# A change to a kernel

A Trainium2 kernel in raw Bass. Each change is traced through the code before it is run; then its result is given, and at the end why.

## The inputs

The reference program's inputs, by name, type and shape:

~~~text
x: float32 [64, 128, 160]
ctx_2048: float32 [64, 77, 256]
fside_S_0: float32 [128]
L0_xattn_a1_wq: float32 [160, 1280]
L0_xattn_a1_wk: float32 [160, 1280]
L0_xattn_a1_wv: float32 [160, 1280]
L0_xattn_a1_wo: float32 [1280, 160]
L0_xattn_a1_bo: float32 [160]
L0_xattn_a2_wq: float32 [160, 1280]
L0_xattn_a2_wk: float32 [256, 1280]
L0_xattn_a2_wv: float32 [256, 1280]
L0_xattn_a2_wo: float32 [1280, 160]
L0_xattn_a2_bo: float32 [160]
L0_xattn_ff_w1: float32 [160, 1280]
L0_xattn_ff_b1: float32 [1280]
L0_xattn_ff_w2: float32 [640, 160]
L0_xattn_ff_b2: float32 [160]
L0_xattn_ln1_g: float32 [160]
L0_xattn_ln1_b: float32 [160]
L0_xattn_ln2_g: float32 [160]
L0_xattn_ln2_b: float32 [160]
L0_xattn_ln3_g: float32 [160]
L0_xattn_ln3_b: float32 [160]
L1_xattn_W_q: float32 [160, 160]
L1_xattn_W_k: float32 [256, 160]
L1_xattn_W_v: float32 [256, 160]
L1_xattn_W_k_ip: float32 [256, 160]
L1_xattn_W_v_ip: float32 [256, 160]
L1_xattn_W_out: float32 [160, 160]
L1_xattn_b_out: float32 [160]
~~~

## The kernel

This version passes the check below. Parts that the changes do not touch are left out, as marked.

~~~python
import concourse.bass as bass
from concourse import mybir
from contextlib import ExitStack
def xattn_program(nc: bass.Bass, D, out: bass.AP):
    fp32 = mybir.dt.float32
    f32r = mybir.dt.float32r
    ALU = mybir.AluOpType
    ACT = mybir.ActivationFunctionType
    AX = mybir.AxisListType.X
    x_dram, ctx_dram = D["x"], D["ctx_2048"]
    B, N, C = x_dram.shape
    T, E = ctx_dram.shape[1:]
    H, DH = 20, 64
    INNER = H * DH
    FF = 4 * C
    GB = 4
    GROUPS = B // GB
    NP = H // 2
    HB = GB // 2
    HT = HB * 128
    U0 = NP * 2
    M = C - 128
    NIP = 4
    TT = T - NIP
    TS = T + NIP + 1
    D1 = C // H
    GS = TT + NIP + 1
    GV = GS + 2 * D1
    W1 = 5
    SCALE0, SCALE1 = DH ** -0.5, D1 ** -0.5
    SEM_SCALE, EPS_LN, EPS_L2 = 0.5, 1e-5, 1e-12
    K0 = [N, T]
    NL0 = 2 * U0
    F = FF // 128
    STEP = 60
    L1_SLOT = [4, 5, 7, 8, 10, 11, 13, 14, 16, 17, 22, 24, 27, 30, 33, 37, 42, 47, 50, 53]
    LAST_L1_SLOT = list(range(4, 14)) + list(range(20, 30))
    L0_SLOT = [s for s in range(STEP) if s not in L1_SLOT]
    NORM_SLOT = {(0, 0): -12, (0, 1): 2, (1, 0): 27, (1, 1): 40, (2, 0): 52, (2, 1): 65, (3, 0): 60, (3, 1): 71}
    FF_SLOT = [55, 55, 56, 56, 57] + [68, 68, 69, 69, 70]
    Q1_SLOT = [62, 73]
    PREP_SLOT = [23, 31]
# ... lines 43 to 50 stand in the diff
            return ctx.enter_context(nc.sbuf_tensor(name, shape, dt))
        def split_weights(name, n):
            return (sb(name + "_hi", [128, n], f32r), sb(name + "_lo", [128, n], f32r),
# ... lines 54 to 59 left out
        w_o = [sb("w_o0", [128, NP, C]), sb("w_o1", [128, NP, C])]
# ... lines 61 to 74 left out
        ident = sb("ident", [128, 128])
# ... lines 76 to 78 left out
        own_head = small[0:H * NIP, :].rearrange("p (h d) -> p h d", d=D1)
        p_half = sb("p_half", [128, H])
        p_mhalf = sb("p_mhalf", [128, GB])
        xres = sb("xres", [128, 3, HB, C])
        x1 = sb("x1", [128, GB, C])
        shared = sb("shared", [128, HB, E])
        cin, gl = shared[0:TS, :, :], shared[:, :, :]
# ... lines 86 to 92 stand in the diff
        mv = sb("mv", [128, HB, 2])
# ... lines 94 to 108 stand in the diff
        vip_sb = spare[0:GB * NIP, 320:320 + C]
        ipTs = spare[0:H * NIP, 480:608]
        q1T = sb("q1T", [128, 2, 2, HT])
        vbd_sb = sb("vbd_sb", [H * NIP, 2, H, D1])
        gv = sb("gv", [TT, 2, NP, GV])
        sip = sb("sip", [128, 2, H, NIP])
        qq = sb("qq", [128, 2, H])
        rr = sb("rr", [128, 2, H])
        r20 = sb("r20", [128, 4, H])
        o1 = sb("o1", [128, 2, H, D1])
        sem4 = sb("sem4", [128, 2, H, NIP])
# ... lines 120 to 130 stand in the diff
        stage_used = sem("stage_used")
        plain_in = sem("plain_in")
        hi_done = sem("hi_done")
# ... lines 134 to 139 left out
            SPLITS.append(([(D[name][128:C, :], M * r, M * r + M) for r in range(4)], tiles[2][:, :], None, n))
        for name, tile in (("L0_xattn_a2_wk", w_kc), ("L0_xattn_a2_wv", w_vc),
                           ("L1_xattn_W_k", w_k1), ("L1_xattn_W_v", w_v1)):
# ... lines 143 to 149 stand in the diff
        PLAIN.append((w_2[:, :, :], D["L0_xattn_ff_w2"].rearrange("(p k) n -> k p n", k=128)))
        for w, t in (("L1_xattn_W_k_ip", w_kip), ("L1_xattn_W_v_ip", w_vip)):
            PLAIN.append((t[:, :, :], D[w].rearrange("(c k) n -> k c n", k=128)))
# ... lines 153 to 161 left out
        with nc.Block() as block:
            @block.sync
            def _(sp):
                count = [0, 0]
                for i, (parts, _, _, n) in enumerate(SPLITS):
                    if i >= 2:
                        sp.wait_ge(stage_used, i - 1)
                    for src, p0, p1 in parts:
                        sp.dma_start(stage[i % 2][p0:p1, 0:n], src).then_inc(stage_in[i % 2], 16)
            @block.scalar
            def _(act):
# ... lines 173 to 175 left out
                for i, (parts, hi, lo, n) in enumerate(SPLITS):
                    count[i % 2] += 16 * len(parts)
                    act.wait_ge(stage_in[i % 2], count[i % 2])
                    nc.scalar.activation(hi, stage[i % 2][:, 0:n], mybir.ActivationFunctionType.Copy)\
# ... lines 180 to 182 left out
            def _(dve):
                for i, (parts, hi, lo, n) in enumerate(SPLITS):
                    s = stage[i % 2]
                    dve.wait_ge(hi_done, i + 1)
                    if lo is not None:
                        nc.vector.tensor_tensor(lo, s[:, 0:n], hi.bitcast(fp32), ALU.subtract).then_inc(stage_used, 1)
                    else:
                        nc.vector.tensor_tensor(hi[M:2 * M], s[M:2 * M, 0:n], hi[M:2 * M].bitcast(fp32), ALU.subtract)
# ... lines 191 to 197 stand in the diff
            def _(pool):
                g = nc.gpsimd
# ... lines 200 to 207 left out
                done(g.memset(ident[:, :], 0.0))
                done(g.affine_select(out=ident[:, :], in_=ident[:, :], compare_op=ALU.not_equal, fill=1.0,
                                     base=0, pattern=[[-1, 128]], channel_multiplier=1))
                done(g.memset(is_ip[:, :], 1.0))
                done(g.affine_select(out=is_ip[:, :], in_=is_ip[:, :], compare_op=ALU.is_ge, fill=0.0,
                                     base=-T, pattern=[[0, 1]], channel_multiplier=1))
                done(g.tensor_scalar(not_ip[:, :], is_ip[:, :], -1.0, 1.0, ALU.mult, ALU.add))
                done(g.memset(own16, 1.0))
                done(g.affine_select(out=own16, in_=own16, compare_op=ALU.is_ge, fill=0.0,
                                     base=0, pattern=[[-D1, 16]], channel_multiplier=1))
                done(g.affine_select(out=own16, in_=own16, compare_op=ALU.is_ge, fill=0.0,
                                     base=D1 - 1, pattern=[[D1, 16]], channel_multiplier=-1))
                done(g.tensor_tensor(head_of_row[:, :], own16[:, 0:4], own16[:, 4:8], ALU.add))
                done(g.tensor_tensor(head_of_row[:, :], head_of_row[:, :], own16[:, 8:12], ALU.add))
                done(g.tensor_tensor(head_of_row[:, :], head_of_row[:, :], own16[:, 12:16], ALU.add))
                done(g.memset(own_head, 1.0))
                done(g.affine_select(out=own_head, in_=own_head, compare_op=ALU.is_ge, fill=0.0,
                                     base=0, pattern=[[-NIP, H], [0, D1]], channel_multiplier=1))
                done(g.affine_select(out=own_head, in_=own_head, compare_op=ALU.is_ge, fill=0.0,
                                     base=NIP - 1, pattern=[[NIP, H], [0, D1]], channel_multiplier=-1))
                pk = pick[:, :, :].rearrange("p b (h n) -> p b h n", n=NIP)
                done(g.memset(pick[:, :, :], 0.0))
                done(g.affine_select(out=pk, in_=pk, compare_op=ALU.not_equal, fill=1.0, base=0,
                                     pattern=[[-NIP, GB], [0, H], [-1, NIP]], channel_multiplier=1))
        names = ["x_in0", "x_in1", "x_in2", "c_in", "out_done0", "out_done1", "job_full",
# ... lines 233 to 239 stand in the diff
                 "qq_done", "n20_done", "d_chain", "tail_part", "sip_done", "sipe_done", "mask_done",
                 "ipT_done", "o1_done", "o1T_done", "y_done", "pool_own"]
        S = {n: sem(n) for n in names}
        def l1_slots(g):
            return L1_SLOT if g < GROUPS - 1 else LAST_L1_SLOT
        UNIT_AT = {}
        for g in range(GROUPS):
            for n, s in enumerate(L0_SLOT):
                UNIT_AT[STEP * g + s] = ("l0", g, n)
            for k, s in enumerate(l1_slots(g)):
                UNIT_AT[STEP * (g + 1) + s] = ("l1", g, k)
# ... lines 251 to 257 stand in the diff
        def slots(at):
            table = {}
# ... lines 260 to 262 left out
        NORMS = sorted((STEP * g + s, g, k, h) for g in range(GROUPS) for (k, h), s in NORM_SLOT.items())
# ... lines 264 to 266 left out
        preps_at = slots((STEP * g + PREP_SLOT[h], (g, h)) for g in range(GROUPS) for h in range(2))
        tails_at = slots((tail_slot(g, b) + d, (g, b, d)) for g in range(GROUPS) for b in range(GB) for d in range(-1, 9))
        def ctx1_slot(g, b):
            return STEP * g + (CTX1_SLOT if g < GROUPS - 1 else LAST_CTX1_SLOT)[b]
        def k1_slot(g, h, r):
            return STEP * g + (K1_SLOT if g < GROUPS - 1 else LAST_K1_SLOT)[h][r]
        late_at = slots(
            [(t + 1, ("v", u[1], u[2] // 2)) for t, u in UNIT_AT.items() if u[0] == "l0" and u[2] % 2 == 0]
            + [(t + (1 if k == 3 else 2), ("xT", g, k, h)) for t, g, k, h in NORMS]
            + [(STEP * g + Q1_SLOT[h], ("q1", g, h)) for g in range(GROUPS) for h in range(2)]
            + [(STEP * g + PREP_SLOT[h] + 1, ("cT", g, h)) for g in range(GROUPS) for h in range(2)]
            + [(tail_slot(g, b) + d, (kind, g, b)) for d, kind in ((5, "ipT"), (6, "ip"), (7, "oT1"), (8, "y"))
               for g in range(GROUPS) for b in range(GB)]
            + [(STEP * g + s + 1, ("down", g, i)) for g in range(GROUPS) for i, s in enumerate(FF_SLOT)]
            + [(STEP * g + s, ("ff", g, i)) for g in range(GROUPS) for i, s in enumerate(FF_SLOT)]
# ... lines 282 to 296 stand in the diff
        def bank(name):
            return PG[JOB[name] % len(PG)]
        def x_of(g, h):
            return xres[:, (2 * g + h) % 3, :, :]
        def block_of(g, n):
# ... lines 302 to 307 stand in the diff
                if g0 >= 0:
                    engine.wait_ge(S["pv_done"], PLACE[("l1", g0, W1 * b0 + W1 - 1)] + 1)
            @block.sync
            def _(sp):
                def load_context(g, h):
                    for rows, t0, t1 in ((slice(0, T), 0, T), (slice(T, T + NIP), TT, T)):
                        sp.dma_start(cin[rows, :, :], ctx_dram[GB * g + HB * h:GB * g + HB * h + HB, t0:t1, :]
                                     .rearrange("b t e -> t b e")).then_inc(S["c_in"], 16)
                def store(g, b):
                    sp.wait_ge(S["y_done"], GB * g + b + 1)
                    sp.dma_start(out[GB * g + b], x1[:, b, :]).then_inc(S[f"out_done{b // HB}"], 16)
                def load_x(g, h):
                    g0, h0 = divmod(2 * g + h - 3, 2)
                    if g0 >= 0:
                        sp.wait_ge(S["down_added"], NTH[("down", g0, F * h0)])
                    sp.dma_start(x_of(g, h), x_dram[GB * g + HB * h:GB * g + HB * h + HB].rearrange("b n c -> n b c"))\
# ... lines 324 to 326 left out
                for g in range(GROUPS + 1):
                    if g >= 2:
                        store(g - 2, 3)
                    if g < GROUPS:
                        if g >= 1:
                            sp.wait_ge(S["h_done"], NTH[("ff", g - 1, 2 * F - 1)])
# ... lines 333 to 337 left out
                    if g < GROUPS:
                        sp.wait_ge(S["job_full"], JOB[("cT", g, 0)] + 1)
# ... lines 340 to 349 left out
            def _(pe):
                mm = nc.tensor.matmul
                tr = nc.tensor.transpose
# ... lines 353 to 376 left out
                def wait_nT(g, k, h):
                    pe.wait_ge(S["nT_act"], NORM[(g, k, h)] + 1)
                    pe.wait_ge(S["nT_dve"], NORM[(g, k, h)] + 1)
                def job(name):
                    kind, g, i = name[0], name[1], name[-1]
                    if JOB[name] >= len(PG):
                        pe.wait_ge(*read_out(JOBS[JOB[name] - len(PG)]))
                    ps = bank(name)
                    if kind == "cT":
                        pe.wait_ge(S["c_dve"], HB * (2 * g + i + 1))
                        for c in range(2):
                            for b in range(HB):
                                last = tr(ps[:, TS * (HB * c + b):TS * (HB * c + b + 1)],
                                          cin[:, b, 128 * c:128 * c + 128], ident[0:TS, 0:TS])
                    elif kind == "xT":
                        pe.wait_ge(S["nx_done"], NORM[name[1:]] + 1)
                        for part in range(2):
                            for b in range(HB):
                                last = tr(ps[:, HT * part + 128 * b:HT * part + 128 * b + 128],
                                          nx[:, b, 128 * part:128 * part + 128], ident[:, :])
                    elif kind == "qk":
                        a, h, p = i // U0, i // NP % 2, i % NP
                        if p == 0:
                            wait_nT(g, a, h)
                            if a == 1:
                                pe.wait_ge(S["cT_act"], 2 * g + h + 1)
                                pe.wait_ge(S["cT_dve"], 2 * g + h + 1)
                        rows160(ps[:, 0:HT], w_q[a], 128 * p, h)
                        if a == 0:
# ... lines 406 to 415 stand in the diff
                            o = ps[0:K0[a], 256 * b:256 * b + 256]
                            if a == 0:
                                last = rows160_out(o, w_v0, 128 * p, 256, h, b)
                            else:
                                last = ctx_rows(o, w_vc, 128 * p, 256, HB * h + b, T)
                    elif kind == "ff":
# ... lines 422 to 424 left out
                        rows160(ps[:, 0:HT], w_1, FF + 128 * t, 2)
                        last = rows160(ps[:, HT:2 * HT], w_1, 128 * t, 2)
                    elif kind == "down":
                        pe.wait_ge(S["h_done"], NTH[("ff", g, i)])
                        for b in range(HB):
                            last = mm(ps[:, C * b:C * b + C], hT[:, NTH[name] % 2, 128 * b:128 * b + 128], w_2[:, i % F, :],
                                      start=True, stop=True)
                    elif kind == "q1":
# ... lines 433 to 453 left out
                    elif kind == "ipT":
                        pe.wait_ge(S["mask_done"], GB * g + i + 1)
                        last = tr(ps[0:H * NIP, 0:128], sip[:, i % 2, :, :].rearrange("p h n -> p (h n)"), ident[:, :])
                    elif kind == "ip":
                        pe.wait_ge(S["ipT_done"], GB * g + i + 1)
                        last = mm(ps[:, 0:C], ipTs[:, :], vbd_sb[:, i % 2, :, :].rearrange("p h d -> p (h d)"),
                                  start=True, stop=True)
                    elif kind == "oT1":
                        pe.wait_ge(S["o1_done"], GB * g + i + 1)
# ... lines 463 to 465 left out
                    elif kind == "y":
                        pe.wait_ge(S["o1T_done"], GB * g + i + 1)
                        mm(ps[:, 0:C], o1T[:, 0:128], w_out[:, :], start=True, stop=False)
                        last = mm(ps[:, 0:C], o1T[96:128, 128:256], small[96:128, :], start=False, stop=True)
                    last.then_inc(S["job_full"], 1)
                def wo(g, n):
                    m, p = NL0 * g + n, n % NP
                    pe.wait_ge(S["ots_done"], m + 1)
                    if p == 0 and m > 0:
                        pe.wait_ge(S["x_done"], block_of(g, n))
                    for b in range(HB):
                        last = mm(PW[:, C * b:C * b + C], OTs[:, n % 2, 128 * b:128 * b + 128], w_o[n // U0][:, p, :],
                                  start=(p == 0 and b == 0), stop=(p == NP - 1), skip_group_check=True)
                    last.then_inc(S["wo_done"], 1)
                def scores(u):
                    place, (layer, g, n) = PLACE[u], u
                    if place >= 2:
                        pe.wait_ge(S["sub_done"], place - 1)
                    ps = PS[place % 2]
                    if layer == "l0":
                        J, kstep = (N, 128) if n < U0 else (T, TS)
                        pe.wait_ge(S["qk_done"], NL0 * g + n + 1)
                        for b in range(HB):
                            last = mm(ps[:, 2 * J * b:2 * J * b + 2 * J], qk[:, n % 2, 0, 128 * b:128 * b + 128],
                                      qk[:, n % 2, 1:3, kstep * b:kstep * b + J], start=True, stop=True)
                    else:
                        b, w = n // W1, n % W1
# ... lines 493 to 497 left out
                        last = mm(ps[:, 0:4 * T], q1T[row:row + 32, h, r, 128 * (b % HB):128 * (b % HB) + 128],
                                  kbd[row:row + 32, r, b % HB, :, :].rearrange("p h t -> p (h t)"),
                                  start=True, stop=True)
# ... lines 501 to 526 stand in the diff
                            pe.wait_ge(S["gv_done"], NTH[("ctx1", g, b)])
                            pe.wait_ge(S["gram_done"], NTH[("ctx1", g, b)])
                        for i in range(4):
                            off = D1 * (i % 2)
                            last = mm(PV[:, GV * i + off:GV * i + off + GS + D1],
                                      PTs[0:TT, place % 2, 128 * i:128 * i + 128],
                                      gv[:, b % 2, 2 * w + i // 2, off:off + GS + D1], start=True, stop=True)
                    last.then_inc(S["pv_done"], 1)
# ... lines 535 to 550 stand in the diff
            def _(act):
                a_ = nc.scalar.activation
                def take(name):
                    act.wait_ge(S["job_full"], JOB[name] + 1)
                    return bank(name)
                def job(name):
                    kind, g, i = name[0], name[1], name[-1]
                    if kind == "cT":
                        w = HB * TS
                        a_(cT[:, :, 0, w * i:w * i + w], take(name)[:, 0:2 * w].rearrange("p (c n) -> p c n", c=2),
                           ACT.Copy).then_inc(S["cT_act"], 1)
                    elif kind == "xT":
                        a_(nT[:, nT_of(name[2], i), 0:2, :].rearrange("p r n -> p (r n)"), take(name)[:, :], ACT.Copy)\
                            .then_inc(S["nT_act"], 1)
                    elif kind == "qk":
                        ps, kw = take(name), HT if i < U0 else HB * TS
                        a_(qk[:, i % 2, 0, :], ps[:, 0:HT], ACT.Copy)
                        for e in range(2):
# ... lines 569 to 579 stand in the diff
                        if NTH[name] > 2:
                            act.wait_ge(S["h_done"], NTH[name] - 2)
                        a_(gl[:, NTH[name] % 2, :], ps[:, 0:HT], ACT.Gelu, bias=b_1[:, F + t:F + t + 1])\
                            .then_inc(S["gelu_done"], 1)
                    elif kind == "q1":
                        a_(q1T[:, i, :, :].rearrange("p r n -> p (r n)"), take(name)[:, :], ACT.Copy)\
                            .then_inc(S["q1_done"], 1)
                    elif kind == "ctx1":
                        ps = take(name)
                        wait_gv_used(act, g, i)
                        a_(gv[:, i % 2, :, D1:D1 + TT], ps[0:TT, 0:TT].unsqueeze(1).to_broadcast([TT, NP, TT]), ACT.Copy)
                        a_(gv[:, i % 2, :, D1 + TT:D1 + T],
                           ps[0:TT, T:T + NIP].unsqueeze(1).to_broadcast([TT, NP, NIP]), ACT.Copy)\
                            .then_inc(S["gram_done"], 1)
                    elif kind == "ipT":
# ... lines 595 to 600 stand in the diff
                    if place >= 2:
                        act.wait_ge(S["pv_done"], place - 1)
                    J = K0[n // U0] if layer == "l0" else TT
                    a_(PTs[0:J, place % 2, :], PT[0:J, :], ACT.Copy).then_inc(S["pts_done"], 1)
                def exp(u):
# ... lines 606 to 612 stand in the diff
                    if g + h:
                        act.wait_ge(S["c_dve"], HB * (2 * g + h))
                    for b in range(HB):
                        if g + h + b:
# ... lines 617 to 625 stand in the diff
                    for g, b, part in tails_at(t):
                        if part == 3:
                            act.wait_ge(S["sip_done"], GB * g + b + 1)
                            e = sip[:, b % 2, :, :]
                            a_(e, e, ACT.Exp).then_inc(S["sipe_done"], 1)
                    for g, h in preps_at(t):
                        context_squares(g, h)
                    for name in late_at(t):
                        job(name)
            @block.vector
            def _(dve):
# ... lines 637 to 642 left out
                def take(name):
                    dve.wait_ge(S["job_full"], JOB[name] + 1)
                    return bank(name)
# ... lines 646 to 690 left out
                def job(name):
                    kind, g, i = name[0], name[1], name[-1]
                    if kind == "cT":
                        ps = take(name)
# ... lines 695 to 697 left out
                        v.tensor_tensor(cT[:, :, 1, w * i:w * i + w], ps, cT[:, :, 0, w * i:w * i + w].bitcast(fp32),
                                        ALU.subtract)
                        for c in range(2):
                            last = v.tensor_copy(cipT[:, c, HB * NIP * i:HB * NIP * (i + 1)].rearrange("p (b n) -> p b n", n=NIP),
                                                 ps[:, c, :].rearrange("p (b t) -> p b t", t=TS)[:, :, TT:T])
                        last.then_inc(S["cT_dve"], 1)
                    elif kind == "xT":
                        ps, n = take(name), nT_of(name[2], i)
                        dve.wait_ge(S["nT_act"], NORM[name[1:]] + 1)
                        v.tensor_tensor(nT[:, n, 2, :], ps[:, 0:HT], nT[:, n, 0, :].bitcast(fp32), ALU.subtract)
                        v.tensor_tensor(nT[64:128, n, 1, :], ps[64:128, HT:2 * HT], nT[64:128, n, 1, :].bitcast(fp32),
# ... lines 709 to 716 stand in the diff
                        dve.wait_ge(S["gelu_done"], NTH[name])
                        v.scalar_tensor_tensor(hT[:, NTH[name] % 2, :], ps[:, HT:2 * HT], b_1[:, t:t + 1],
                                               gl[:, NTH[name] % 2, :], ALU.add, ALU.mult).then_inc(S["h_done"], 1)
                    elif kind == "down":
                        h, t = i // F, i % F
                        ps = take(name)
# ... lines 723 to 729 left out
                        v.tensor_tensor(x1[:, HB * h:HB * h + HB, :], ps[:, 0:HB * C].rearrange("p (b c) -> p b c", c=C),
                                        x, ALU.add).then_inc(S["down_added"], 1)
                    elif kind == "k1":
# ... lines 733 to 744 left out
                    elif kind == "vip":
                        v.tensor_copy(vip_sb[:, :], take(name)[0:GB * NIP, 0:C]).then_inc(S["vip_done"], 1)
                    elif kind == "ctx1":
# ... lines 748 to 753 left out
                        v.tensor_tensor(vbd_sb[:, i % 2, :, :],
                                        ps[0:H * NIP, TS + C:TS + 2 * C].rearrange("p (h d) -> p h d", d=D1),
                                        own_head, ALU.mult).then_inc(S["gv_done"], 1)
                    elif kind == "ip":
                        o = o1[:, i % 2, :, :].rearrange("p h d -> p (h d)")
                        v.tensor_tensor(o, take(name)[:, 0:C], o, ALU.add).then_inc(S["o1_done"], 1)
                    elif kind == "y":
                        if i % HB == 0:
                            dve.wait_ge(S["bias_added"], NORM[(g, 3, i // HB)] + 1)
                        v.tensor_tensor(x1[:, i, :], take(name)[:, 0:C], x1[:, i, :], ALU.add).then_inc(S["y_done"], 1)
                def block_out(g, n):
                    dve.wait_ge(S["wo_done"], NL0 * g + n + 1)
                    dve.wait_ge(S["bias_added"], NORM[(g, n // U0, n // NP % 2)] + 1)
                    x = x_of(g, n // NP % 2)
                    v.tensor_tensor(x, PW[:, 0:HB * C].rearrange("p (b c) -> p b c", c=C), x, ALU.add)\
                        .then_inc(S["x_done"], 1)
                def softmax_in(u):
# ... lines 771 to 808 stand in the diff
                        v.tensor_tensor(o1[:, b % 2, 4 * w + h:4 * w + 3 + h:2, :], pv,
# ... lines 810 to 818 stand in the diff
                    if part == 0:
                        dve.wait_ge(S["n20_done"], j + 1)
                        then(v.tensor_tensor(r20[:, 1, :], r20[:, 0, :], rr[:, k, :], ALU.mult))
                        then(v.tensor_scalar(r20[:, 2, :], r20[:, 1, :], EPS_L2, None, ALU.max))
                        v.reciprocal(r20[:, 3, :], r20[:, 2, :]).then_inc(S["tail_part"], 1)
                    elif part == 1:
                        dve.wait_ge(S["tail_part"], 4 * j + 1)
                        then(v.scalar_tensor_tensor(sem4[:, k, :, :], sem4[:, k, :, :], SEM_SCALE,
                                                    r20[:, 3, :].unsqueeze(2).to_broadcast([128, H, NIP]), ALU.mult, ALU.mult))
                        v.scalar_tensor_tensor(e, e, SCALE1, sem4[:, k, :, :], ALU.mult, ALU.add)\
                            .then_inc(S["tail_part"], 1)
                    else:
                        dve.wait_ge(S["tail_part"], 4 * j + 2)
                        v.tensor_reduce(r20[:, 1, :], e, AX, ALU.max).then_inc(S["tail_part"], 1)
                        dve.wait_ge(S["tail_part"], 4 * j + 3)
                        v.tensor_tensor(e, e, r20[:, 1, :].unsqueeze(2).to_broadcast([128, H, NIP]), ALU.subtract)\
                            .then_inc(S["sip_done"], 1)
                def image_probs(g, b, part):
                    e, j = sip[:, b % 2, :, :], GB * g + b
                    if part == 3:
                        dve.wait_ge(S["sipe_done"], j + 1)
                        then(v.tensor_reduce(r20[:, 2, :], e, AX, ALU.add))
                        v.reciprocal(r20[:, 3, :], r20[:, 2, :]).then_inc(S["tail_part"], 1)
                    else:
                        dve.wait_ge(S["tail_part"], 4 * j + 4)
                        then(v.tensor_scalar(r20[:, 2, :], r20[:, 3, :], fside[:, 0:1], None, ALU.mult))
# ... lines 845 to 856 stand in the diff
                        job(name)
                    for g, k, h in norms_at(t):
# ... lines 859 to 866 left out
                    for g, b, part in tails_at(t):
                        if 0 <= part < 3:
                            image_scores(g, b, part)
                        elif 3 <= part < 5:
                            image_probs(g, b, part)
            @block.gpsimd
            def _(pool):
                gp = nc.gpsimd
# ... lines 875 to 879 left out
                def rstd_of(g, k, h):
                    pool.wait_ge(S["ln_stats"], REAL_NORM[(g, k, h)] + 1)
                    then(gp.tensor_scalar(vp[:, :].unsqueeze(2), mv[:, :, 1:2], EPS_LN, None, ALU.add))
                    gp.tensor_tensor(rstd[:, :], vp[:, :], p_mhalf[:, 0:HB], ALU.pow).then_inc(S["rstd_done"], 1)
                def add_bias(g, k, h):
# ... lines 885 to 887 left out
                    else:
                        x = x1[:, HB * h:HB * h + HB, :]
# ... lines 890 to 896 stand in the diff
                            add_bias(g, k, h)
                    for g, k, h in norms_at(t):
                        if k == 3:
                            add_bias(g, k, h)
                    for g, h in preps_at(t):
                        pool.wait_ge(S["c_sq"], HB * (2 * g + h + 1))
                        gp.tensor_tensor(cst[:, 1, :], cst[:, 0, :], p_half[0:TS, 0:HB], ALU.pow).then_inc(S["c_pow"], 1)
                    for g, b, part in tails_at(t):
                        if part == -1:
                            pool.wait_ge(S["qq_done"], W1 * (GB * g + b + 1))
                            gp.tensor_tensor(r20[:, 0, :], qq[:, b % 2, :], p_half[:, :], ALU.pow).then_inc(S["n20_done"], 1)
# ... lines 908 to 929 left out
~~~

## The check

Each version is built for the chip and then run in the instruction-level simulator with its race detector on. The run must end, and the outputs must be finite and agree with the reference within bounds. A version can fail by a data race, a semaphore race, a deadlock, NaN or inf, wrong values, a read of memory that it has not written, or a refusal by the build. The simulator fills memory that was never written with NaN and refuses most reads of bytes that still belong to an earlier tile.

## Change 1, to the kernel above

~~~diff
--- before.py
+++ after.py
@@ -43,8 +43,8 @@
     VIP_SLOT = 53
     K1_SLOT = {0: (54, 57), 1: (77, 78)}
     LAST_K1_SLOT = {0: (54, 57), 1: (74, 75)}
-    CTX1_SLOT = {0: 58, 1: 65, 2: 81, 3: 88}
-    LAST_CTX1_SLOT = {0: 58, 1: 65, 2: 79, 3: 84}
+    CTX1_SLOT = {0: 58, 1: 65, 2: 82, 3: 89}
+    LAST_CTX1_SLOT = {0: 58, 1: 65, 2: 80, 3: 85}
     ctx = ExitStack()
     with ctx:
         def sb(name, shape, dt=fp32):
@@ -86,7 +86,6 @@
         cT = sb("cT", [128, 2, 2, GB * TS], f32r)
         cipT = sb("cipT", [128, 2, GB * NIP])
         cst = sb("cst", [TS, 4, HB])
-        lt = sb("lt", [128, HB, C])
         nx = sb("nx", [128, HB, 256])
         nT = sb("nT", [128, 3, 3, HT], f32r)
         st6 = sb("st6", [128, HB, 6])
@@ -94,15 +93,15 @@
         rstd = sb("rstd", [128, HB])
         vp = sb("vp", [128, HB])
         qk = sb("qk", [128, 2, 3, HT])
-        v_sb = sb("v_sb", [128, 2, HB, 4, DH + 1])
-        SE = sb("SE", [128, 3, 512])
+        v_sb = sb("v_sb", [128, 2, HB, 2, 3, DH])
+        SE = sb("SE", [128, 4, 512])
         PTs = sb("PTs", [128, 2, 512])
-        work = sb("work", [128, 1024])
-        ON = work[:, 0:512].rearrange("p (i n) -> p i n", i=2)
-        OTs = work[:, 512:1024].rearrange("p (i n) -> p i n", i=2)
+        OTs = sb("OTs", [128, 2, HT])
         mx = sb("mx", [128, 2, 4])
+        sums = sb("sums", [128, 2, 4])
         rs = sb("rs", [128, 2, 4])
         hT = sb("hT", [128, 2, HT])
+        lt = hT[:, :, :].rearrange("p a b -> p (a b)")[:, 0:HB * C].rearrange("p (b c) -> p b c", c=C)
         kbd = sb("kbd", [128, 2, HB, 4, T])
         spare = kbd[:, 1, :, :, :].rearrange("p b h t -> p (b h t)")
         pick = spare[0:GB * NIP, 0:GB * H * NIP].rearrange("p (b m) -> p b m", b=GB)
@@ -120,11 +119,11 @@
         o1T = sb("o1T", [128, 256])
         own16 = r20[:, 0, 0:16]
         csq = nx[0:TS, 0, :]
-        PG = [ctx.enter_context(nc.psum_tensor(f"PG{i}", [128, 512], fp32)) for i in range(2)]
+        PG = [ctx.enter_context(nc.psum_tensor(f"PG{i}", [128, 512], fp32)) for i in range(3)]
         PW = ctx.enter_context(nc.psum_tensor("PW", [128, 512], fp32))
         PS = [ctx.enter_context(nc.psum_tensor(f"PS{i}", [128, 512], fp32)) for i in range(2)]
         PT = ctx.enter_context(nc.psum_tensor("PT", [128, 512], fp32))
-        PVS = [ctx.enter_context(nc.psum_tensor(f"PV{i}", [128, 512], fp32)) for i in range(2)]
+        PVS = [ctx.enter_context(nc.psum_tensor(f"PV{i}", [128, 512], fp32)) for i in range(1)]
         def sem(name):
             return ctx.enter_context(nc.semaphore(name))
         stage_in = [sem("stage_in0"), sem("stage_in1")]
@@ -143,7 +142,7 @@
             n = D[name].shape[1]
             for c in range(2):
                 SPLITS.append(([(D[name][128 * c:128 * c + 128, :], 0, 128)], tile[:, c, 0, :], tile[:, c, 1, :], n))
-        stage = [SE[:, :, :].rearrange("p a b -> p (a b)"), qk[:, :, :, :].rearrange("p a i b -> p (a i b)")]
+        stage = [SE[:, 0:3, :].rearrange("p a b -> p (a b)"), qk[:, :, :, :].rearrange("p a i b -> p (a i b)")]
         PLAIN = []
         for a, w in enumerate(("L0_xattn_a1_wo", "L0_xattn_a2_wo")):
             PLAIN.append((w_o[a][:, :, :], D[w].rearrange("(p k) n -> k p n", k=128)))
@@ -191,7 +190,7 @@
                         nc.vector.tensor_tensor(hi[3 * M:4 * M], s[3 * M:4 * M, 0:n], hi[3 * M:4 * M].bitcast(fp32),
                                                 ALU.subtract).then_inc(stage_used, 1)
                 dve.wait_ge(stage_used, len(SPLITS))
-                nc.vector.memset(v_sb[:, :, :, :, :], 1.0)
+                nc.vector.memset(v_sb[:, :, :, :, :, :], 0.0)
                 nc.vector.memset(gv[:, :, :, :], 1.0)
                 nc.vector.memset(qk[:, :, :, :], 0.0)
             @block.gpsimd
@@ -233,7 +232,7 @@
                  "ln_stats", "ln_t", "rstd_done", "nx_done", "nT_act", "nT_dve", "bias_added",
                  "c_sq", "c_pow", "c_dve", "cT_act", "cT_dve",
                  "qk_done", "v_done",
-                 "s_done", "mx_done", "sub_done", "exp_done", "pt_done", "pts_done", "pv_done", "rs_done",
+                 "s_done", "mx_done", "sub_done", "exp_done", "sum_done", "p_done", "pt_done", "pts_done", "pv_done", "rs_done", "rr_done",
                  "on_done", "ots_done", "wo_done", "x_done",
                  "gelu_done", "h_done", "down_added",
                  "q1_done", "kbd_done", "vip_done", "gram_done", "gv_done",
@@ -251,7 +250,7 @@
         PLACE = {UNIT_AT[t]: i for i, t in enumerate(sorted(UNIT_AT))}
         FIRST, LAST = -STEP // 4, STEP * GROUPS + STEP
         def tail_slot(g, b):
-            return STEP * (g + 1) + l1_slots(g)[W1 * b + W1 - 1] + 5
+            return STEP * (g + 1) + l1_slots(g)[W1 * b + W1 - 1] + 6
         def l0_at(t):
             u = UNIT_AT.get(t)
             return u if u is not None and u[0] == "l0" else None
@@ -282,15 +281,15 @@
             + [(k1_slot(g, h, r), ("k1", g, r, h)) for g in range(GROUPS) for h in range(2) for r in range(2)]
             + [(STEP * g + VIP_SLOT, ("vip", g, 0)) for g in range(GROUPS)]
             + [(ctx1_slot(g, b), ("ctx1", g, b)) for g in range(GROUPS) for b in range(GB)])
-        def mid_jobs(t):
-            return [(kind,) + l0_at(t + d)[1:] for kind, d in (("qk", 2), ("ot", -4)) if l0_at(t + d) is not None]
-        JOBS = [j for t in range(FIRST, LAST) for j in mid_jobs(t) + late_at(t)]
+        def qk_at(t):
+            return [("qk",) + l0_at(t + 2)[1:]] if l0_at(t + 2) is not None else []
+        JOBS = [j for t in range(FIRST, LAST) for j in qk_at(t) + late_at(t)]
         JOB = {name: n for n, name in enumerate(JOBS)}
         NTH, seen = {}, {}
         for name in JOBS:
             NTH[name] = seen[name[0]] = seen.get(name[0], 0) + 1
         def read_out(name):
-            freed_by = {"xT": "nT_dve", "qk": "qk_done", "ot": "ots_done", "v": "v_done", "cT": "cT_dve", "ff": "h_done",
+            freed_by = {"xT": "nT_dve", "qk": "qk_done", "v": "v_done", "cT": "cT_dve", "ff": "h_done",
                         "down": "down_added", "q1": "q1_done", "k1": "kbd_done", "vip": "vip_done",
                         "ctx1": "gv_done", "ipT": "ipT_done", "ip": "o1_done", "oT1": "o1T_done", "y": "y_done"}
             return S[freed_by[name[0]]], NTH[name]
@@ -302,6 +301,12 @@
             return 4 * g + n // NP
         def nT_of(k, h):
             return h if k < 2 else 2
+        UNITS = [UNIT_AT[t] for t in sorted(UNIT_AT)]
+        def l1_count(g, k):
+            return GB * W1 * g + k + 1
+        def pv_read(place):
+            layer, g, n = UNITS[place]
+            return (S["ots_done"], NL0 * g + n + 1) if layer == "l0" else (S["on_done"], l1_count(g, n))
         with nc.Block() as block:
             def wait_gv_used(engine, g, b):
                 g0, b0 = divmod(GB * g + b - 2, GB)
@@ -406,10 +411,6 @@
                             last = rows160(ps[:, HT:2 * HT], w_k0, 128 * p, h)
                         else:
                             last = ctx_cols(ps[:, HT:HT + HB * TS], w_kc, 128 * p, h)
-                    elif kind == "ot":
-                        pe.wait_ge(S["on_done"], PLACE[("l0", g, i)] + 1)
-                        for b in range(HB):
-                            last = tr(ps[:, 128 * b:128 * b + 128], ON[:, i % 2, 128 * b:128 * b + 128], ident[:, :])
                     elif kind == "v":
                         a, h, p = 2 * i // U0, 2 * i // NP % 2, 2 * i % NP
                         for b in range(HB):
@@ -501,26 +502,30 @@
                     last.then_inc(S["s_done"], 1)
                 def probs_transposed(u):
                     place, (layer, g, n) = PLACE[u], u
-                    pe.wait_ge(S["exp_done"], place + 1)
+                    if layer == "l0":
+                        pe.wait_ge(S["p_done"], NL0 * g + n + 1)
+                    else:
+                        pe.wait_ge(S["exp_done"], place + 1)
                     if place >= 1:
                         pe.wait_ge(S["pts_done"], place)
                     J = K0[n // U0] if layer == "l0" else TT
                     for i in range(4):
-                        last = tr(PT[0:J, 128 * i:128 * i + 128], SE[:, place % 3, J * i:J * i + J], ident[:, :])
+                        last = tr(PT[0:J, 128 * i:128 * i + 128], SE[:, place % 4, J * i:J * i + J], ident[:, :])
                     last.then_inc(S["pt_done"], 1)
                 def probs_v(u):
                     place, (layer, g, n) = PLACE[u], u
                     pe.wait_ge(S["pts_done"], place + 1)
-                    PV = PVS[place % 2]
-                    if place >= 2:
-                        pe.wait_ge(S["on_done"], place - 1)
+                    PV = PVS[place % len(PVS)]
+                    if place >= len(PVS):
+                        pe.wait_ge(*pv_read(place - len(PVS)))
                     if layer == "l0":
                         pe.wait_ge(S["v_done"], (NL0 * g + n) // 2 + 1)
                         J = K0[n // U0]
                         for i in range(4):
-                            last = mm(PV[:, (DH + 1) * i:(DH + 1) * (i + 1)],
-                                      PTs[0:J, place % 2, 128 * i:128 * i + 128],
-                                      v_sb[0:J, n // 2 % 2, i // 2, 2 * (n % 2) + i % 2, :], start=True, stop=True)
+                            b, e = divmod(i, 2)
+                            last = mm(PV[:, 128 * b:128 * b + 128],
+                                      v_sb[0:J, n // 2 % 2, b, n % 2, e:e + 2, :].rearrange("p c d -> p (c d)"),
+                                      PTs[0:J, place % 2, 128 * i:128 * i + 128], start=(e == 0), stop=(e == 1))
                     else:
                         b, w = n // W1, n % W1
                         if w == 0:
@@ -535,16 +540,14 @@
                 for t in range(FIRST, LAST):
                     if t + 1 in UNIT_AT:
                         scores(UNIT_AT[t + 1])
-                    if t - 1 in UNIT_AT:
-                        probs_transposed(UNIT_AT[t - 1])
-                    if l0_at(t + 2) is not None:
-                        job(("qk",) + l0_at(t + 2)[1:])
-                    if l0_at(t - 5) is not None:
-                        wo(*l0_at(t - 5)[1:])
+                    if t - 2 in UNIT_AT:
+                        probs_transposed(UNIT_AT[t - 2])
+                    for name in qk_at(t):
+                        job(name)
                     if l0_at(t - 4) is not None:
-                        job(("ot",) + l0_at(t - 4)[1:])
-                    if t - 2 in UNIT_AT:
-                        probs_v(UNIT_AT[t - 2])
+                        wo(*l0_at(t - 4)[1:])
+                    if t - 3 in UNIT_AT:
+                        probs_v(UNIT_AT[t - 3])
                     for name in late_at(t):
                         job(name)
             @block.scalar
@@ -569,11 +572,6 @@
                             last = a_(qk[DH * e:DH * e + DH, i % 2, 1 + e, 0:kw], ps[DH * e:DH * e + DH, HT:HT + kw],
                                       ACT.Copy)
                         last.then_inc(S["qk_done"], 1)
-                    elif kind == "ot":
-                        ps, m = take(name), NL0 * g + i
-                        if m >= 2:
-                            act.wait_ge(S["wo_done"], m - 1)
-                        a_(OTs[:, i % 2, :], ps[:, 0:HT], ACT.Copy).then_inc(S["ots_done"], 1)
                     elif kind == "ff":
                         h, t = i // F, i % F
                         ps = take(name)
@@ -595,6 +593,13 @@
                         a_(ipTs[:, :], take(name)[0:H * NIP, 0:128], ACT.Copy).then_inc(S["ipT_done"], 1)
                     elif kind == "oT1":
                         a_(o1T[:, :], take(name)[:, 0:256], ACT.Copy).then_inc(S["o1T_done"], 1)
+                def ot_out(u):
+                    place, (layer, g, n) = PLACE[u], u
+                    m = NL0 * g + n
+                    act.wait_ge(S["pv_done"], place + 1)
+                    if m >= 2:
+                        act.wait_ge(S["wo_done"], m - 1)
+                    a_(OTs[:, n % 2, :], PVS[place % len(PVS)][:, 0:HT], ACT.Copy).then_inc(S["ots_done"], 1)
                 def pt_out(u):
                     place, (layer, g, n) = PLACE[u], u
                     act.wait_ge(S["pt_done"], place + 1)
@@ -606,7 +611,7 @@
                     place, (layer, g, n) = PLACE[u], u
                     act.wait_ge(S["sub_done"], place + 1)
                     J, scale = (K0[n // U0], SCALE0) if layer == "l0" else (TT, SCALE1)
-                    e = SE[:, place % 3, 0:4 * J]
+                    e = SE[:, place % 4, 0:4 * J]
                     a_(e, e, ACT.Exp, scale=scale).then_inc(S["exp_done"], 1)
                 def context_squares(g, h):
                     act.wait_ge(S["c_in"], 32 * (2 * g + h + 1))
@@ -617,9 +622,11 @@
                             act.wait_ge(S["c_sq"], HB * (2 * g + h) + b)
                         a_(csq, cin[:, b, :], ACT.Square, accum_out=cst[:, 0, b:b + 1]).then_inc(S["c_sq"], 1)
                 for t in range(FIRST, LAST):
-                    if t - 1 in UNIT_AT:
-                        pt_out(UNIT_AT[t - 1])
-                    for name in mid_jobs(t):
+                    if l0_at(t - 4) is not None:
+                        ot_out(UNIT_AT[t - 4])
+                    if t - 2 in UNIT_AT:
+                        pt_out(UNIT_AT[t - 2])
+                    for name in qk_at(t):
                         job(name)
                     if t in UNIT_AT:
                         exp(UNIT_AT[t])
@@ -709,8 +716,8 @@
                                         ALU.subtract).then_inc(S["nT_dve"], 1)
                     elif kind == "v":
                         ps, J = take(name), K0[2 * i // U0]
-                        v.tensor_copy(v_sb[0:J, i % 2, :, :, 0:DH],
-                                      ps[0:J, :].rearrange("p (b h d) -> p b h d", b=HB, h=4)).then_inc(S["v_done"], 1)
+                        v.tensor_copy(v_sb[0:J, i % 2, :, :, 0:3:2, :].rearrange("p b q e d -> p (b q) e d"),
+                                      ps[0:J, :].rearrange("p (b e d) -> p b e d", b=2 * HB, e=2)).then_inc(S["v_done"], 1)
                     elif kind == "ff":
                         h, t = i // F, i % F
                         ps = take(name)
@@ -771,38 +778,39 @@
                     place, (layer, g, n) = PLACE[u], u
                     dve.wait_ge(S["s_done"], place + 1)
                     J, step = (K0[n // U0],) * 2 if layer == "l0" else (TT, T)
-                    e = SE[:, place % 3, 0:4 * J]
+                    e = SE[:, place % 4, 0:4 * J]
                     sc = PS[place % 2][:, 0:4 * step].rearrange("p (i j) -> p i j", j=step)
                     v.tensor_reduce(mx[:, place % 2, :], sc[:, :, 0:J], AX, ALU.max).then_inc(S["mx_done"], 1)
                     dve.wait_ge(S["mx_done"], place + 1)
-                    if place >= 3:
-                        dve.wait_ge(S["pt_done"], place - 2)
+                    if place >= 4:
+                        dve.wait_ge(S["pt_done"], place - 3)
                     last = v.tensor_tensor(e.rearrange("p (i j) -> p i j", j=J), sc[:, :, 0:J],
                                            mx[:, place % 2, :].unsqueeze(2).to_broadcast([128, 4, J]), ALU.subtract)
                     if layer == "l1":
                         b, w = n // W1, n % W1
+                        if w == 0 and GB * g + b >= 2:
+                            dve.wait_ge(S["job_full"], JOB[("ipT",) + divmod(GB * g + b - 2, GB)] + 1)
                         last = v.tensor_copy(sip[:, b % 2, 4 * w:4 * w + 4, :], sc[:, :, TT:T])
                     last.then_inc(S["sub_done"], 1)
+                def prob_sums(u):
+                    place, (layer, g, n) = PLACE[u], u
+                    m, J = NL0 * g + n, K0[n // U0]
+                    dve.wait_ge(S["exp_done"], place + 1)
+                    v.tensor_reduce(sums[:, n % 2, :], SE[:, place % 4, 0:4 * J].rearrange("p (i j) -> p i j", j=J), AX, ALU.add)\
+                        .then_inc(S["sum_done"], 1)
+                    dve.wait_ge(S["sum_done"], m + 1)
+                    if m >= 2:
+                        dve.wait_ge(S["p_done"], m - 1)
+                    v.reciprocal(rs[:, n % 2, :], sums[:, n % 2, :]).then_inc(S["rs_done"], 1)
                 def unit_out(u):
                     place, (layer, g, n) = PLACE[u], u
-                    PV = PVS[place % 2]
+                    PV, j = PVS[place % len(PVS)], l1_count(g, n)
                     dve.wait_ge(S["pv_done"], place + 1)
-                    if layer == "l0":
-                        m = NL0 * g + n
-                        o = PV[:, 0:4 * (DH + 1)].rearrange("p (i d) -> p i d", d=DH + 1)
-                        v.reciprocal(rs[:, n % 2, :].unsqueeze(2), o[:, :, DH:DH + 1]).then_inc(S["rs_done"], 1)
-                        dve.wait_ge(S["rs_done"], place + 1)
-                        if m >= 2:
-                            dve.wait_ge(S["job_full"], JOB[("ot",) + divmod(m - 2, NL0)] + 1)
-                        v.tensor_tensor(ON[:, n % 2, :].rearrange("p (i d) -> p i d", d=DH), o[:, :, 0:DH],
-                                        rs[:, n % 2, :].unsqueeze(2).to_broadcast([128, 4, DH]), ALU.mult)\
-                            .then_inc(S["on_done"], 1)
-                        return
                     b, w = n // W1, n % W1
                     o = PV[:, 0:4 * GV].rearrange("p (i d) -> p i d", d=GV)
                     r = rr[:, b % 2, 4 * w:4 * w + 4]
-                    v.reciprocal(r.unsqueeze(2), o[:, :, D1 + T:D1 + T + 1]).then_inc(S["rs_done"], 1)
-                    dve.wait_ge(S["rs_done"], place + 1)
+                    v.reciprocal(r.unsqueeze(2), o[:, :, D1 + T:D1 + T + 1]).then_inc(S["rr_done"], 1)
+                    dve.wait_ge(S["rr_done"], j)
                     for h in range(2):
                         pv = PV[:, 0:4 * GV].rearrange("p (q d) -> p q d", d=2 * GV)\
                             [:, :, (2 * GV - D1) * h:(2 * GV - D1) * h + D1]
@@ -810,9 +818,9 @@
                                         r[:, h:3 + h:2].unsqueeze(2).to_broadcast([128, 2, D1]), ALU.mult)
                     v.tensor_tensor(sem4[:, b % 2, 4 * w:4 * w + 4, :], o[:, :, D1 + TT:D1 + T],
                                     r.unsqueeze(2).to_broadcast([128, 4, NIP]), ALU.mult)
-                    gp = SE[:, place % 3, 0:4 * TT].rearrange("p (i j) -> p i j", j=TT)
+                    gp = SE[:, place % 4, 0:4 * TT].rearrange("p (i j) -> p i j", j=TT)
                     v.tensor_tensor(gp, o[:, :, D1:D1 + TT], gp, ALU.mult).then_inc(S["on_done"], 1)
-                    dve.wait_ge(S["on_done"], place + 1)
+                    dve.wait_ge(S["on_done"], j)
                     v.tensor_reduce(qq[:, b % 2, 4 * w:4 * w + 4], gp, AX, ALU.add).then_inc(S["qq_done"], 1)
                 def image_scores(g, b, part):
                     k, e, j = b % 2, sip[:, b % 2, :, :], GB * g + b
@@ -845,12 +853,14 @@
                         v.tensor_tensor(e, e, r20[:, 2, :].unsqueeze(2).to_broadcast([128, H, NIP]), ALU.mult)\
                             .then_inc(S["mask_done"], 1)
                 for t in range(FIRST, LAST):
-                    if t - 3 in UNIT_AT:
-                        unit_out(UNIT_AT[t - 3])
+                    if t - 4 in UNIT_AT and l0_at(t - 4) is None:
+                        unit_out(UNIT_AT[t - 4])
                     if t in UNIT_AT:
                         softmax_in(UNIT_AT[t])
-                    if l0_at(t - 5) is not None and l0_at(t - 5)[2] % NP == NP - 1:
-                        block_out(*l0_at(t - 5)[1:])
+                    if l0_at(t - 1) is not None:
+                        prob_sums(UNIT_AT[t - 1])
+                    if l0_at(t - 4) is not None and l0_at(t - 4)[2] % NP == NP - 1:
+                        block_out(*l0_at(t - 4)[1:])
                     for g, h in preps_at(t):
                         context_scale(g, h)
                     for name in late_at(t):
@@ -890,7 +900,16 @@
                         pool.wait_ge(S["nx_done"], NORM[(g, k, h)] + 1)
                     gp.tensor_tensor(x, x, bias[:, k, :].unsqueeze(1).to_broadcast([128, HB, C]), ALU.add)\
                         .then_inc(S["bias_added"], 1)
+                def normalise(u):
+                    place, (layer, g, n) = PLACE[u], u
+                    J = K0[n // U0]
+                    pool.wait_ge(S["rs_done"], NL0 * g + n + 1)
+                    e = SE[:, place % 4, 0:4 * J].rearrange("p (i j) -> p i j", j=J)
+                    gp.tensor_tensor(e, e, rs[:, n % 2, :].unsqueeze(2).to_broadcast([128, 4, J]), ALU.mult)\
+                        .then_inc(S["p_done"], 1)
                 for t in range(FIRST, LAST):
+                    if l0_at(t - 1) is not None:
+                        normalise(UNIT_AT[t - 1])
                     for g, k, h in norms_at(t - 1):
                         if k < 3:
                             rstd_of(g, k, h)
~~~

### Trace

1. The hunks in order.
- CTX1_SLOT entries for b=2,3 move one slot later.
- `lt` loses its own buffer and becomes a view of `hT`.
- `v_sb` becomes [128,2,HB,2,3,DH]; SE gets 4 slots; `work`/ON go; OTs stands alone; `sums` is new.
- PSUM: PG 2→3, PVS 2→1.
- `stage[0]` is SE[:,0:3]; the `v_sb` memset becomes 0.0; semaphores sum_done, p_done and rr_done are added; tail_slot is +6.
- The "ot" job goes. `pv_read` and `l1_count` appear.
- PE: transposes at t-2, wo at t-4, probs_v at t-3 with swapped operands. ACT: `ot_out`. DVE: `prob_sums`, a sip wait, unit_out for l1 only, at t-4. Pool: `normalise`.

2. Shapes and space. Four stripes of M rows make 128, so M=32, C=160, D1=8, F=5 and HT=256. PSUM is 3+1+2+1+1 = 8 banks. SBUF per partition: SE +2048, v_sb 4160→6144 = +1984, work→OTs −2048, lt −1280, sums +32: net +736 bytes. `stage[0]` stays 1536 wide.

3. Are the values still right in probs_v? For b,e the stationary operand is `v_sb[0:J, n // 2 % 2, b, n % 2, e:e + 2, :]`: [v0,0] for e=0 and [0,v1] for e=1, because index 1 keeps the memset zero. The output is [128, 128] at column 128*b: rows 0–63 head 0, rows 64–127 head 1, tokens along columns. That is what the removed transpose of ON gave. `start=(e == 0)` at b=1 clears the bank's written-bits, but the b=0 pair is complete by then and its data stay, as the Trainium skill says of first_mm. The v copy takes column 256b+64(2q+e) to (b q), e, d; dims b and q merge (strides 384, 192). Values agree.

4. Can v_sb be overwritten under a reader? The v job for pair i is at T_i+1. Unit 2i-3 sits at T_i-3 or earlier, so its probs_v is at T_i or earlier on PE. DVE's copy waits job_full of the v job, issued later; the Trainium skill states matmuls complete in program order. Ordered.

5. SE at four slots. Place p: subtract and exp at s, sums and normalise at s+1, transposes at s+2, l1 product at s+4. The next writer, p+4, waits `pt_done, place - 3`, so place p has been transposed. For l1, unit_out(t-4) precedes softmax_in(t) on DVE. For l0, p_done precedes the transposes. Normalise in place follows rs_done, which follows sum_done; `rs` reuse waits `p_done, m - 1`. NL0=40 keeps the parity of n equal to that of m. Pool's operands are all SBUF.

6. One PV bank: is every read closed before the next write? `pv_read(place - 1)` gives ots_done (ACT's copy) after an l0 unit, and on_done of l1_count after an l1 unit. on_done sits on the gp multiply, the last PV read in unit_out; earlier reads precede it on DVE's queue, and qq reads SE. on_done and rr_done are now incremented only by l1 units, in order g, k, matching `GB * W1 * g + k + 1`. rs_done, sum_done and p_done count l0 units only. Printed waits were all recounted.

7. Does this circle? At PE slot t, probs_v(t-3) needs the reader of the previous place, at earliest t-4: ACT's first op or DVE's first op of slot t. Those need pv_done from PE slot t-1. ot_out also needs wo_done of m-2, at PE slot t-2 or earlier. wo(t-4) needs ots_done from ACT's first op. probs_transposed(t-2) needs Pool slot t-1, which needs DVE slot t-1. block_out at DVE slot t needs PE's wo of slot t, and nothing ahead of that wo waits for later DVE work. First trip: place 0 skips the pv wait. Block 0 ends at slot 19, block_out at 23, next wo at 24: no cycle.

8. PTs and OTs. pt_out(p) at s+2 waits pv_done of p-2, issued by PE at s+1 when slots are dense. OTs waits wo_done m-1. Both closed.

9. PG with three banks. JOBS is qk_at(t)+late_at(t); PE issues qk then late, and waits read_out of the job three back. Dropping "ot" from JOBS and freed_by is consistent.

10. The sip wait. Last group: b0 ends at 8, tail at 14, ipT at 19, b2's first unit at 20. scores(20) is issued in PE slot 19 before ipT, so s_done no longer covers the transpose read of sip[0]. The added `job_full` wait for ipT of j-2 covers it. b1: 13→24, b3 begins at 25. Normal group: 10→21 against 22. Its feeder mask_done comes at tail+4, slot 18, so there is no cycle.

11. vbd_sb and gv under shifted tails. ip(b0) is at last+12 = 82 (last group 80), the same slot as ctx1 of b2; b1 gives 89 and 85. ip(g,b3) now lands at 53+12=65, where ctx1(g+1,1) also stands. The list puts tail jobs ahead of ctx1; `slots` is partly left out, and at 81 the earlier version already needed ip ahead of ctx1 in a shared slot. PE issuing ip first makes ctx1's job_full cover the read. gv is needed by b2's probs_v at 85, after 82.

12. `lt` on `hT`: does a norm hit live hT? Real norms fall at 48, 52, 62, 65, 27 and 40. xT comes two slots after, so lt should be dead about one slot later. ff writes hT at 55–57 and 68–70; the downs run at 56–58 and 69–71. DVE takes each down's job_full before a norm at 62 or 65, so PE has finished reading. A k=3 norm at 71 follows the late jobs on DVE. The norm body is left out; if it runs on DVE, as ln_stats and nx_done order suggests, the view is safe through DVE's waits between a norm and the next ff, such as `softmax_in`'s on `mx_done`.

13. o1[b%2]: b2's unit_out at 24 waits pv_done of PE slot 23, after oT1(b0) at 21. y(g,3) at 67 precedes the second-half downs from 69. Closed.

14. Weighing: no fault stands. The riskiest accesses are sip's overwrite, closed by the new ipT wait, and the lt view of hT, closed by down's job_full with the slot gaps. What remains is the unseen norm lines. The forecast is a pass.

Verdict before the run: it passes the check (chance of passing: 80 in 100).

### Result

The version passed the check. It also gave the right result on a Trainium2 chip.

## Why change 1 passed

A near version failed with a data race:

~~~text
RaceCondition: Single-core race (core 0)
WRITE(sip) without proper synchronization with prior op READ(sip) which is PE instruction #1624, but this WRITE is only synchronized with PE instructions through #1623.
Prior Instruction I-2817 :  PE Matmult wait:S[mask_done]>=1 out=[dt.float32@PG0_set:[[512, 80], [1, 128]]] in=[dt.float32@ident_set:[[128, 128], [1, 128]], dt.float32@sip_set:[[160, 128], [1, 80]]] start_tensor_calc=True stop_tensor_calc=True is_transpose=True tile_size=(128, 128) tile_position=(0, 0)  update:S[job_full]++1
[cut]
~~~

From that version to this one:

~~~diff
--- before.py
+++ after.py
@@ -789,4 +789,6 @@
                     if layer == "l1":
                         b, w = n // W1, n % W1
+                        if w == 0 and GB * g + b >= 2:
+                            dve.wait_ge(S["job_full"], JOB[("ipT",) + divmod(GB * g + b - 2, GB)] + 1)
                         last = v.tensor_copy(sip[:, b % 2, 4 * w:4 * w + 4, :], sc[:, :, TT:T])
                     last.then_inc(S["sub_done"], 1)
~~~

The place nearest to breaking is the reuse of `sip[:, b % 2]`. The change moves `tail_slot` from +5 to +6, so the ipT job of image b stands at its last l1 unit +11.

With the ordinary slots, ipT(b0) is at 10+11=21 and b2's first unit at 22. PE issues `scores(UNIT_AT[t + 1])` at the head of slot 21, ahead of the late jobs. The `s_done` that DVE awaits in slot 22 therefore says nothing about the transpose reading `sip`. With the last group's slots the pair is 19 and 20, the same gap.

The added wait on `job_full` for ipT of `GB * g + b - 2` closes it: the increment sits on the transpose itself, and DVE waits before the copy for w == 0. Later units of that image follow on DVE's queue.

The near version lacks only this wait. Its message names the transpose with `mask_done>=1`, the first ipT, as PE #1624, while the `sip` write is ordered only through #1623. That write is likely b2's first copy.

In the kernel before the change, +5 put ipT at 20 (18 in the last group), before those scores on PE, so `s_done` covered it. The rule, that a wait covers only work up to the awaited increment, comes from the message and the code.

The trace in hindsight. The forecast was right, and step 10 decided it: the `sip` overwrite and its added wait.

One false figure: step 10, right after "Normal group: 10→21 against 22", says "Its feeder mask_done comes at tail+4, slot 18". For the normal group the tail is 16 and mask_done 20; 18 belongs to the last group. The absence of a cycle still holds, since mask_done's slot precedes ipT's in both. Step 7's "at earliest t-4" has the bound reversed: the unit before the one at t-3 stands at t-4 at the latest, and earlier where slots are empty; the argument holds, since an earlier reader only helps.

Step 12 rested on the left-out norm body, and step 11 partly on the left-out body of `slots`. The simulator pass settles both doubts for the simulator, and the correct chip result agrees. Space and shape figures recount correctly.

To carry over. When a change moves a late job by even one slot, recheck every buffer that the semaphore of a later-issued instruction had protected: here `scores` for t+1 is issued before slot t's late jobs, so once ipT stands in slot t that `s_done` no longer covers the transpose.
